# A change to a kernel

A Trainium2 kernel in raw Bass. Each change is traced through the code before it is run; then its result is given, and at the end why.

## The inputs

From the reference program:

~~~python
kernel_name = 'mk_metaformer_d1_conv_nhwc768_r2_ca2980'
~~~

The reference program's inputs, by name, type and shape:

~~~text
x: float32 [1, 48, 48, 384]
L0_conv_qkv_w: float32 [384, 1152]
L0_conv_qkv_b: float32 [1152]
L0_conv_proj_w: float32 [384, 384]
L0_conv_proj_b: float32 [384]
L0_conv_rel_pos_h: float32 [95, 32]
L0_conv_rel_pos_w: float32 [95, 32]
L0_ffn_Wg: float32 [384, 8]
L0_ffn_bg: float32 [8]
L0_ffn_W1: float32 [8, 384, 1536]
L0_ffn_b1: float32 [8, 1536]
L0_ffn_W2: float32 [8, 1536, 384]
L0_ffn_b2: float32 [8, 384]
~~~

## The kernel

This version passes the check below. Parts that the changes do not touch are left out, as marked.

~~~python
from contextlib import ExitStack
import concourse.bass as bass
from concourse import mybir
F32 = mybir.dt.float32
F32R = mybir.dt.float32r
ACT = mybir.ActivationFunctionType
ALU = mybir.AluOpType
AX = mybir.AxisListType
P = 128
SIDE = 48
S = SIDE * SIDE
C = 384
KC = C // P
HEADS = 12
HD = C // HEADS
TILES = S // P
TB = 384
# ... lines 18 to 26 left out
def phase_qkv(nc, x, qkv_w, qkv_b, qkv_b_t, qk_hi_d, qk_lo_d, v_d):
    GT = 6
    with ExitStack() as ctx:
        def sb(name, shape, dt=F32):
            return ctx.enter_context(nc.sbuf_tensor(name, shape, dt))
        def sem(name):
            return ctx.enter_context(nc.semaphore(name))
# ... lines 34 to 52 left out
        v_sb = sb("v_sb", [P, HEADS, TILES, VW], F32R)
# ... lines 54 to 71 left out
        lo_ok = sem("lo_ok")
# ... lines 73 to 81 left out
        def _(sp):
# ... lines 83 to 88 left out
            with sp.Fori(0, BLOCKS // 2) as i:
                for par in range(2):
                    blk = 2 * i + par
                    sp.wait_ge(hi_ok, OPB * blk + QK_TILES)
                    sp.wait_ge(lo_ok, OPB * blk + QK_TILES)
# ... lines 94 to 98 left out
            sp.wait_ge(lo_ok, OPB * BLOCKS)
            for h in range(HEADS):
# ... lines 101 to 103 left out
            sp.wait_ge(v_out, 16 * HEADS)
        @block.gpsimd
        def _(pool):
            for par in range(2):
                pool.sem_inc(st_out[par], 32)
# ... lines 109 to 114 left out
        def _(act):
# ... lines 116 to 120 left out
            with act.Fori(0, BLOCKS // 2) as i:
# ... lines 122 to 135 left out
        def _(dve):
            dve.sem_inc(vf_ok, TPB)
# ... lines 138 to 146 left out
            for g in range(TILES // GT):
# ... lines 148 to 162 left out
                if g == 0:
                    dve.wait_ge(w_hi_ok, 1)
                    dve.tensor_tensor(w_lo[:], w_raw[:], w_hi[:].bitcast(F32), ALU.subtract).then_inc(w_lo_ok, 1)
            with dve.Fori(0, BLOCKS // 2) as i:
                for par in range(2):
                    blk = 2 * i + par
                    for t in range(TPB):
                        tile = bass.ds(TPB * blk + t, 1)
                        last = dve.tensor_scalar(xn[par][:, t, :], x_sb[:, tile, :].rearrange("p a c -> p (a c)"),
                                                 mv[:, tile, 0:1].rearrange("p a c -> p (a c)"), rstd[:, tile],
                                                 ALU.subtract, ALU.mult)
                    last.then_inc(xn_ok, 1)
                    dve.wait_ge(xt_hi_ok, blk + 1)
                    dve.tensor_tensor(xt_lo[par][:], ps_t[:, :, 0:TB], xt_hi[par][:].bitcast(F32),
                                      ALU.subtract).then_inc(xt_lo_ok, 1)
                    for m in range(QK_TILES):
                        dve.wait_ge(hi_ok, OPB * blk + m + 1)
                        dve.scalar_tensor_tensor(qk_lo[par][:, m, :], ps_y[:, m % 3, 0:TB], b_qk[:, m:m + 1],
                                                 qk_hi[par][:, m, :].bitcast(F32), ALU.add, ALU.subtract).then_inc(lo_ok, 1)
# ... lines 182 to 184 left out
                    for t in range(TPB):
                        dve.wait_ge(hi_ok, OPB * blk + QK_TILES + t + 1)
                        tile = bass.ds(TPB * blk + t, 1)
                        dve.tensor_tensor(v_sb[:, :, tile, HD:2 * HD],
                                          v_f[:, t, :].rearrange("p (h a d) -> p h a d", a=1, d=HD),
                                          v_sb[:, :, tile, 0:HD].bitcast(F32), ALU.subtract).then_inc(lo_ok, 1)
        @block.tensor
        def _(pe):
            pe.wait_ge(ident_ok, 2)
            pe.wait_ge(w_lo_ok, 1)
            with pe.Fori(0, BLOCKS // 2) as i:
                for par in range(2):
# ... lines 197 to 205 left out
                    for m in range(QK_TILES):
                        if m < 3:
                            pe.wait_ge(vf_ok, TPB * blk + m + 1)
                        else:
                            pe.wait_ge(lo_ok, OPB * blk + m - 2)
# ... lines 211 to 216 left out
                    for t in range(TPB):
                        pe.wait_ge(lo_ok, OPB * blk + t + 4)
# ... lines 219 to 224 left out
def phase_rel(nc, rel_t, qk_hi_d, qk_lo_d, rel_hi_d, rel_lo_d):
    with ExitStack() as ctx:
        def sb(name, shape, dt=F32):
            return ctx.enter_context(nc.sbuf_tensor(name, shape, dt))
        def sem(name):
            return ctx.enter_context(nc.semaphore(name))
# ... lines 231 to 235 left out
        GROUPS = HEADS // HPT
# ... lines 237 to 255 left out
        def _(sp):
            for r in range(3):
                sp.dma_start(tab_raw[r * HD:(r + 1) * HD, :, :], rel_t.rearrange("a d n -> d a n")).then_inc(tab_in, 16)
            with sp.Fori(0, GROUPS) as g:
# ... lines 260 to 268 left out
                        sp.dma_start(d[bass.ds(g * HPT, HPT), a * SIDE:(a + 1) * SIDE, :].rearrange("h r n -> r h n"),
                                     o[a][:].bitcast(F32)).then_inc(r_out[a], 16)
            for a in range(2):
                sp.wait_ge(r_out[a], 32 + 32 * GROUPS)
        @block.gpsimd
        def _(pool):
            for a in range(2):
                pool.sem_inc(r_out[a], 32)
            pool.sem_inc(ps_ok, 1)
            pool.memset(neg_lo[:], 0.0).then_inc(mask_ok, 1)
            pool.wait_ge(mask_ok, 1)
            pool.memset(neg_lo[HD:2 * HD, :], -1.0).then_inc(mask_ok, 1)
        @block.tensor
        def _(pe):
            pe.wait_ge(tab_ok, 1)
            with pe.Fori(0, GROUPS) as g:
                pe.wait_ge(q_in, 48 * g + 48)
                for f in range(FILLS):
                    a, bank = f // (FILLS // 2), f % BANKS
                    pe.wait_ge(r_lo, FILLS * g + f + 1)
                    for n in range(CPB):
                        c = (f * CPB + n) % SIDE
                        own = slice(c, S, SIDE) if a == 0 else slice(c * SIDE, (c + 1) * SIDE)
                        last = pe.matmul(ps[0:SIDE, bank, n * NQ:(n + 1) * NQ],
                                         tab[:, a, SIDE - 1 - c:REL - c], q_sb[:, :, own], start=True, stop=True)
                    last.then_inc(ps_ok, 1)
        def places(o, f):
            c = f * CPB % SIDE
            v = o[:].rearrange("r h (y x) -> r h y x", x=SIDE)
            if f < FILLS // 2:
                return v[:, :, :, c:c + CPB].rearrange("r h y c -> r c h y")
            return v[:, :, c:c + CPB, :].rearrange("r h c x -> r c h x")
        def results(bank):
            return ps[0:SIDE, bank, 0:CPB * NQ].rearrange("r (c h y) -> r c h y", c=CPB, h=HPT)
        @block.scalar
        def _(act):
            act.wait_ge(tab_in, 48)
            act.copy(tab_hi[:], tab_raw[:]).then_inc(tab_hi_ok, 1)
            with act.Fori(0, GROUPS) as g:
                for f in range(FILLS):
                    a = f // (FILLS // 2)
                    if f % (FILLS // 2) == 0:
                        act.wait_ge(r_out[a], 32 * g + 32)
                    act.wait_ge(ps_ok, FILLS * g + f + 2)
                    act.copy(places(out_hi[a], f), results(f % BANKS)).then_inc(r_hi, 1)
        @block.vector
        def _(dve):
            dve.sem_inc(r_lo, BANKS)
            dve.wait_ge(mask_ok, 2)
            dve.wait_ge(tab_hi_ok, 1)
            dve.scalar_tensor_tensor(tab[:], tab_hi[:].bitcast(F32), neg_lo[0:K3, :], tab_raw[:], ALU.mult, ALU.add).then_inc(tab_ok, 1)
            with dve.Fori(0, GROUPS) as g:
                for f in range(FILLS):
                    a = f // (FILLS // 2)
                    dve.wait_ge(r_hi, FILLS * g + f + 1)
                    dve.tensor_tensor(places(out_lo[a], f), results(f % BANKS), places(out_hi[a], f).bitcast(F32),
                                      ALU.subtract).then_inc(r_lo, 1)
QB = 2 * TB
QBLOCKS = S // QB
VARIANTS = TILES // 3
# ... lines 329 to 335 stand in the diff
    with ExitStack() as ctx:
        def sb(name, shape, dt=F32):
            return ctx.enter_context(nc.sbuf_tensor(name, shape, dt))
        def sem(name):
            return ctx.enter_context(nc.semaphore(name))
        query_hi = [sb(f"query_hi{i}", [P, S], F32R) for i in range(2)]
        key_hi = [sb(f"key_hi{i}", [P, S], F32R) for i in range(2)]
        query_rest = [sb(f"query_rest{i}", [TOP, VARIANTS, QB], F32R) for i in range(QBLOCKS)]
        key_rest = [sb(f"key_rest{i}", [TOP, S], F32R) for i in range(2)]
        val = [sb(f"val{i}", [P, TILES, VW], F32R) for i in range(2)]
        p_hi = [sb(f"p_hi{i}", [P, 2, TB], F32R) for i in range(RING)]
        p_lo = [sb(f"p_lo{i}", [P, 2, TB], F32R) for i in range(RING)]
        p_f = [sb(f"p_f{i}", [P, 2, TB]) for i in range(2)]
        hot_hi = sb("hot_hi", [P, S])
        hot_rest = sb("hot_rest", [P, S])
        ident = sb("ident2", [P, P])
        mx = [sb(f"mx{i}", [P, 6, 3]) for i in range(QBLOCKS)]
        neg_m = [sb(f"neg_m{i}", [P, 6]) for i in range(QBLOCKS)]
        neg_mt = [sb(f"neg_mt{i}", [6, P], F32R) for i in range(QBLOCKS)]
        o_t = [sb(f"o_t{i}", [VW, 2, TB]) for i in range(2)]
        ps_s = ctx.enter_context(nc.psum_tensor("ps_s", [P, 4, 512], F32))
        ps_m = ctx.enter_context(nc.psum_tensor("ps_m", [P, 2, 512], F32))
        ps_o = ctx.enter_context(nc.psum_tensor("ps_o", [P, 2, 512], F32))
        hot_ok = sem("hot_ok")
        hot_hi_ok = sem("hot_hi_ok")
        hot_rest_ok = sem("hot_rest_ok")
        hi_in = [sem(f"hi_in{i}") for i in range(2)]
        kv_in = [sem(f"kv_in{i}") for i in range(2)]
        rest_in = [sem(f"rest_in{i}") for i in range(QBLOCKS)]
        m_out = sem("m_out")
# ... lines 366 to 372 stand in the diff
        neg_ok = sem("neg_ok")
        turned = sem("turned2")
        negt_ok = sem("negt_ok")
        acc_a = sem("acc_a")
        acc_d = sem("acc_d")
        ot_out = [sem(f"ot_out{i}") for i in range(2)]
        block = ctx.enter_context(nc.Block())
        loop_heads = HEADS - 2
        def chunk_at(h, par, k):
# ... lines 382 to 387 stand in the diff
            return None if b is None or (last and b < 2) else b
        @block.sync
        def _(sp):
            def load_hi(h, par):
                rows = bass.ds(h * HD, HD)
                krows = bass.ds(C + h * HD, HD)
                sp.dma_start(key_hi[par][0:HD, :].bitcast(F32), qk_hi_d[krows, :]).then_inc(hi_in[par], 16)
                sp.dma_start(query_hi[par][0:HD, :].bitcast(F32), qk_hi_d[rows, :]).then_inc(hi_in[par], 16)
                sp.dma_start(query_hi[par][HD:P, :].bitcast(F32), rel_hi_d[bass.ds(h, 1), :, :].rearrange("a r n -> (a r) n")).then_inc(hi_in[par], 16)
            def load_kv(h, par):
                krows = bass.ds(C + h * HD, HD)
                sp.dma_start(key_rest[par][0:HD, :].bitcast(F32), qk_hi_d[krows, :]).then_inc(kv_in[par], 16)
                sp.dma_start(key_rest[par][HD:2 * HD, :].bitcast(F32), qk_lo_d[krows, :]).then_inc(kv_in[par], 16)
                sp.dma_start(val[par][:].bitcast(F32).rearrange("p t w -> p (t w)"), v_d[bass.ds(h, 1), :, :].rearrange("a p n -> (a p) n")).then_inc(kv_in[par], 16)
            def load_rest(h, b):
                rows = bass.ds(h * HD, HD)
                dst = query_rest[b]
                cols = slice(b * QB, (b + 1) * QB)
                def shared(src):
                    return src.rearrange("r (a n) -> r a n", a=1).broadcast_to([src.shape[0], VARIANTS, QB])
                rel = rel_lo_d[bass.ds(h, 1), :, cols].rearrange("a r n -> (a r) n")
                sp.dma_start(dst[0:HD, :, :].bitcast(F32), shared(qk_lo_d[rows, cols])).then_inc(rest_in[b], 16)
                sp.dma_start(dst[HD:2 * HD, :, :].bitcast(F32), shared(qk_hi_d[rows, cols])).then_inc(rest_in[b], 16)
                sp.dma_start(dst[2 * HD:2 * HD + SIDE, :, :].bitcast(F32), shared(rel[0:SIDE, :])).then_inc(rest_in[b], 16)
                sp.dma_start(dst[2 * HD + SIDE:TOP - 1, :, :].bitcast(F32),
                             rel[SIDE:2 * SIDE, :].rearrange("(v r) n -> r v n", r=VROWS)).then_inc(rest_in[b], 16)
            def load_max(h, b):
                row = m_d[bass.ds(h, 1), b * QB:(b + 1) * QB]
                sp.wait_ge(negt_ok, QBLOCKS * h + b + 1)
                sp.dma_start(row.rearrange("a (t p) -> (a t) p", p=P), neg_mt[b][:].bitcast(F32)).then_inc(m_out, 16)
                sp.wait_ge(m_out, 16 * (QBLOCKS * h + b + 1))
                sp.dma_start(query_rest[b][TOP - 1:TOP, :, :].bitcast(F32),
                             row.rearrange("r (a n) -> r a n", a=1).broadcast_to([1, VARIANTS, QB])).then_inc(rest_in[b], 16)
            def store(h, par, b):
                g = (QBLOCKS * par + b) % 2
                sp.wait_ge(acc_a, QBLOCKS * h + b + 2)
                sp.wait_ge(acc_d, QBLOCKS * h + b + 2)
                sp.dma_start(ot_d[bass.ds(h, 1), :, b * QB:(b + 1) * QB].rearrange("a r n -> (a r) n"),
                             o_t[g][:].rearrange("r c n -> r (c n)")).then_inc(ot_out[g], 16)
            def head(h, par, last=False):
                if not last:
                    sp.wait_ge(s_ok, UNITS * h + LEAD)
                    load_hi(h + 1, 1 - par)
                load_max(h, 2)
                if not last:
                    sp.wait_ge(pv_ok, UNITS * h + RING)
                    load_kv(h + 1, 1 - par)
                for b in range(QBLOCKS):
                    if not last:
                        sp.wait_ge(s_ok, UNITS * h + TILES * (b + 1))
                        load_rest(h + 1, b)
                    store(h, par, b)
                    if not last and b < 2:
                        load_max(h + 1, b)
            sp.wait_ge(hot_hi_ok, 2)
            load_hi(0, 0)
            sp.wait_ge(hot_rest_ok, 2)
            load_kv(0, 0)
            for b in range(QBLOCKS):
                load_rest(0, b)
            for b in range(2):
                load_max(0, b)
            with sp.Fori(0, loop_heads // 2) as i:
                for par in range(2):
                    head(2 * i + par, par)
            head(HEADS - 2, 0)
            head(HEADS - 1, 1, last=True)
            for g in range(2):
                sp.wait_ge(ot_out[g], 16 + 16 * QBLOCKS * HEADS // 2)
        @block.gpsimd
        def _(pool):
            for g in range(2):
                pool.sem_inc(ot_out[g], 16)
            n = 0
            def made(ins):
                nonlocal n
                n += 1
                ins.then_inc(hot_ok, 1)
                pool.wait_ge(hot_ok, n)
            def fill_where(m, base, pattern):
                view = m[:].rearrange("p (y x) -> p y x", x=SIDE) if len(pattern) == 2 else m[:].rearrange("p (v y x) -> p v y x", y=VROWS, x=SIDE)
                made(pool.affine_select(out=view, in_=view, compare_op=ALU.not_equal, fill=1.0, base=base,
                                        pattern=pattern, channel_multiplier=1))
            made(pool.memset(hot_hi[:], 0.0))
            fill_where(hot_hi, -HD, [[0, SIDE], [-1, SIDE]])
            fill_where(hot_hi, -(HD + SIDE), [[-1, SIDE], [0, SIDE]])
            made(pool.memset(hot_rest[:], 0.0))
            fill_where(hot_rest, -2 * HD, [[0, SIDE], [-1, SIDE]])
            fill_where(hot_rest, -(2 * HD + SIDE), [[0, VARIANTS], [-1, VROWS], [0, SIDE]])
            fill_where(hot_rest, -(TOP - 1), [[0, SIDE], [0, SIDE]])
# ... lines 478 to 483 stand in the diff
                tile = slice(s // 3 * P, (s // 3 + 1) * P)
                for c in range(2):
                    keys = slice(s % 3 * QB + c * TB, s % 3 * QB + (c + 1) * TB)
                    last = pe.matmul(ps[:, c, 0:TB], query_hi[tp][:, tile], key_hi[tp][:, keys], start=True, stop=True)
                last.then_inc(mm_ok, 1)
            def scores(n, par, idx, turn=None):
                b, j = idx // TILES, idx % TILES
                bank = 2 * (idx % 2)
                pe.wait_ge(f_ok, n + 1)
                if turn is not None:
                    pe.transpose(ps_s[0:6, bank, TB:TB + P], neg_m[turn][:], ident[:])
                for c in range(2):
                    pe.matmul(ps_s[:, bank + c, 0:TB], key_hi[par][:, j * P:(j + 1) * P],
                              query_hi[par][:, b * QB + c * TB:b * QB + (c + 1) * TB], start=True, stop=False)
                for c in range(2):
# ... lines 499 to 507 stand in the diff
                                         start=(j == 0 and part is p_hi), stop=(j == TILES - 1 and part is p_lo))
                last.then_inc(pv_ok, 1)
            def head(h, par, last=False):
                for k in range(UNITS):
                    up, idx = unit_at(par, k)
                    if not (last and up != par):
                        turn = turned_at(k, last)
                        if idx == 0:
                            pe.wait_ge(kv_in[up], 48 * ((h + 1) // 2 + 1) if isinstance(h, int) else 48 * (h0 + 1 + par))
                        if idx % TILES == 0:
                            pe.wait_ge(rest_in[idx // TILES], 80 * (h + 1 + (up != par)))
                        if turn is not None:
                            pe.wait_ge(neg_ok, QBLOCKS * (h + (turn < 2)) + turn + 1)
                        scores(UNITS * h + k + LEAD, up, idx, turn)
                    tp, s = chunk_at(h, par, k)
                    if not (last and tp != par):
                        if s == 0:
                            pe.wait_ge(hi_in[tp], 48 * ((h + 1) // 2 + 1) if isinstance(h, int) else 48 * (h0 + 1 + par))
                        pe.wait_ge(mx_ok, UNITS * (h + 1) + k - SHIFT)
                        chunk(tp, s, ps_m)
# ... lines 528 to 534 stand in the diff
                if s >= 3:
                    pe.wait_ge(mx_ok, s - 2)
                chunk(0, s, spare[s % 3])
                for b in range(2):
                    if s == TILES * (b + 1) + 3:
                        if b == 0:
                            pe.wait_ge(hot_ok, 9)
                        pe.wait_ge(neg_ok, b + 1)
                        pe.transpose(ps_o[0:6, b, 0:P], neg_m[b][:], ident[:]).then_inc(turned, 1)
            pe.wait_ge(mx_ok, UNITS - SHIFT)
            pe.wait_ge(kv_in[0], 48)
            pe.wait_ge(rest_in[0], 80)
            for idx in range(LEAD):
                scores(idx, 0, idx)
            pe.wait_ge(negt_ok, 2)
            with pe.Fori(0, loop_heads // 2) as h0:
                for par in range(2):
                    head(2 * h0 + par, par)
            head(HEADS - 2, 0)
# ... lines 554 to 573 stand in the diff
                        act.wait_ge(pv_ok, UNITS * h + k + 1 + RING)
                        act.wait_ge(ot_out[g], out_count(h, par, b))
                        act.copy(o_t[g][:, 0, :], ps_o[0:VW, 0, 0:TB]).then_inc(acc_a, 1)
            def out_count(h, par, b):
                return 16 * ((QBLOCKS * par + b) // 2) + 16 * QBLOCKS * half(h, par) + 16
            def half(h, par):
                return (h - par) // 2 if isinstance(h, int) else h0
            act.wait_ge(hot_ok, 3)
            for i in range(2):
                act.copy(key_hi[i][:], hot_hi[:]).then_inc(hot_hi_ok, 1)
            act.sem_inc(acc_a, 1)
            act.sem_inc(f_ok, 2)
            for b in range(2):
                act.wait_ge(turned, b + 1)
                act.copy(neg_mt[b][:], ps_o[0:6, b, 0:P]).then_inc(negt_ok, 1)
            for idx in range(LEAD):
                exps(idx, 0, idx)
            with act.Fori(0, loop_heads // 2) as h0:
                for par in range(2):
                    head(2 * h0 + par, par)
            head(HEADS - 2, 0)
            head(HEADS - 1, 1, last=True)
        @block.vector
        def _(dve):
            def reduce(count, s, ps):
                dve.wait_ge(mm_ok, count + 1)
                dve.tensor_reduce(mx[s // TILES][:, s // 3 % 6, s % 3:s % 3 + 1], ps[:, :, 0:TB], AX.XY, ALU.max).then_inc(mx_ok, 1)
# ... lines 601 to 618 stand in the diff
                        dve.wait_ge(pv_ok, UNITS * h + k + 1 + RING)
                        dve.wait_ge(ot_out[g], out_count(h, par, b))
                        dve.tensor_copy(o_t[g][:, 1, :], ps_o[0:VW, 1, 0:TB]).then_inc(acc_d, 1)
            def out_count(h, par, b):
                return 16 * ((QBLOCKS * par + b) // 2) + 16 * QBLOCKS * half(h, par) + 16
# ... lines 624 to 630 stand in the diff
                dve.tensor_copy(key_rest[i][:], hot_rest[0:TOP, :]).then_inc(hot_rest_ok, 1)
# ... lines 632 to 638 stand in the diff
            head(HEADS - 2, 0)
            head(HEADS - 1, 1, last=True)
EXPERTS = 8
TOP_K = 2
FF = 4 * C
QUARTERS = 4
FQ = FF // QUARTERS
FC = FQ // P
def phase_proj(nc, x, ot_d, proj_w, proj_b, gate_w, gate_b, x1, xt_hi, xt_lo, comb):
    with ExitStack() as ctx:
        def sb(name, shape, dt=F32):
            return ctx.enter_context(nc.sbuf_tensor(name, shape, dt))
        def sem(name):
            return ctx.enter_context(nc.semaphore(name))
        oh = sb("oh", [P, KC, S])
        ol = sb("ol", [P, KC, S])
        rsum = sb("rsum", [HEADS, S])
        spread = sb("spread", [HEADS, KC, P])
        o_f = [sb(f"o_f{i}", [P, KC, TB]) for i in range(2)]
        o_hi = [sb(f"o_hi{i}", [P, KC, TB], F32R) for i in range(2)]
        o_lo = [sb(f"o_lo{i}", [P, KC, TB], F32R) for i in range(2)]
        w_raw = sb("pw_raw", [P, KC, C])
        w_hi = sb("pw_hi", [P, KC, C], F32R)
        w_lo = sb("pw_lo", [P, KC, C], F32R)
        g_raw = sb("g_raw", [P, KC, EXPERTS])
        g_hi = sb("g_hi", [P, KC, EXPERTS], F32R)
        g_lo = sb("g_lo", [P, KC, EXPERTS], F32R)
        g_b = sb("g_b", [EXPERTS, 1])
        p_b = sb("p_b", [P, C])
        ident = sb("ident3", [P, P])
        stats = sb("stats2", [P, TILES, 6])
        mv = sb("mv2", [P, TILES, 2])
        veps = sb("veps2", [P, TILES])
        root = sb("root2", [P, TILES])
        rstd = sb("rstd2", [P, TILES])
        nt = sb("nt2", [P, TILES])
        xn = [sb(f"xnn{i}", [P, TPB, C]) for i in range(2)]
        logit_t = rsum[0:EXPERTS, :]
        gate = sb("gate", [P, TILES, EXPERTS])
        gate_e = sb("gate_e", [P, TILES, EXPERTS])
        beats = sb("beats", [P, EXPERTS, TILES, EXPERTS])
        rank = sb("rank", [P, TILES, EXPERTS])
        top = sb("top", [P, TILES])
        ps_r = ctx.enter_context(nc.psum_tensor("ps_r", [P, KC, 512], F32))
        ps_y = ctx.enter_context(nc.psum_tensor("ps_y2", [P, TPB, 512], F32))
        ps_g = ctx.enter_context(nc.psum_tensor("ps_g", [P, 2, 512], F32))
        ps_t = [ps_r, ps_y]
        o_in = sem("o_in")
        x_in = sem("x_in2")
        w_in = sem("w_in2")
        const_ok = sem("const_ok")
        w_hi_ok = sem("w_hi_ok2")
        w_lo_ok = sem("w_lo_ok2")
        x_ok = sem("x_ok")
        o_sum = sem("o_sum")
        r_ok = sem("r_ok")
        spread_ok = sem("spread_ok")
        of_ok = sem("of_ok")
        ohi_ok = sem("ohi_ok")
# ... lines 698 to 714 left out
        def _(sp):
# ... lines 716 to 723 left out
            sp.wait_ge(o_in, 16 * (2 * HEADS + 1))
        @block.gpsimd
        def _(pool):
# ... lines 727 to 737 left out
            pool.wait_ge(o_in, 16 * (2 * HEADS + 1))
            with pool.Fori(0, BLOCKS) as b:
# ... lines 740 to 742 left out
        def _(pe):
# ... lines 744 to 751 left out
            with pe.Fori(0, BLOCKS // 2) as i:
# ... lines 753 to 769 left out
            with pe.Fori(0, BLOCKS // 2) as i:
# ... lines 771 to 773 left out
                for par in range(2):
# ... lines 775 to 778 left out
                    for n, (w, v) in enumerate([(g_hi, xt_hi), (g_lo, xt_hi), (g_hi, xt_lo)]):
# ... lines 780 to 789 left out
        def _(act):
# ... lines 791 to 798 left out
            with act.Fori(0, BLOCKS // 2) as i:
# ... lines 800 to 805 left out
            with act.Fori(0, BLOCKS // 2) as i:
# ... lines 807 to 816 left out
        def _(dve):
# ... lines 818 to 822 left out
            dve.sem_inc(x1_ok, TPB)
            dve.sem_inc(of_ok, 1)
            dve.sem_inc(lt_ok, 2)
# ... lines 826 to 830 left out
            dve.tensor_tensor(w_lo[:], w_raw[:], w_hi[:].bitcast(F32), ALU.subtract).then_inc(w_lo_ok, 1)
            dve.tensor_tensor(g_lo[:], g_raw[:], g_hi[:].bitcast(F32), ALU.subtract).then_inc(w_lo_ok, 1)
            dve.wait_ge(o_in, 16 * (2 * HEADS + 1))
# ... lines 834 to 840 left out
            with dve.Fori(0, BLOCKS // 2) as i:
                for par in range(2):
                    normalised(i, par)
                for par in range(2):
                    dve.wait_ge(ohi_ok, 2 * i + par + 1)
                    dve.tensor_tensor(o_lo[par][:], o_f[par][:], o_hi[par][:].bitcast(F32), ALU.subtract).then_inc(olo_ok, 1)
# ... lines 847 to 867 left out
            with dve.Fori(0, BLOCKS // 2) as i:
                for par in range(2):
                    blk = 2 * i + par
                    for t in range(TPB):
                        tile = bass.ds(TPB * blk + t, 1)
                        last = dve.tensor_scalar(xn[par][:, t, :], x1[:, tile, :].rearrange("p a c -> p (a c)"),
                                                 mv[:, tile, 0:1].rearrange("p a c -> p (a c)"), rstd[:, tile],
                                                 ALU.subtract, ALU.mult)
                    last.then_inc(xn_ok, 1)
                for par in range(2):
# ... lines 878 to 880 left out
                    dve.tensor_tensor(xt_lo[:, :, cols], ps_t[par][:, :, 0:TB], xt_hi[:, :, cols].bitcast(F32),
                                      ALU.subtract).then_inc(tlo_ok, 1)
# ... lines 883 to 888 left out
            dve.tensor_tensor(gate[:], logits, over(top[:]), ALU.subtract).then_inc(e_in, 1)
# ... lines 890 to 902 left out
def phase_experts(nc, w1_u, b1_t, w2_u, b2, out, x1, xt_hi, xt_lo, comb):
    with ExitStack() as ctx:
        def sb(name, shape, dt=F32):
            return ctx.enter_context(nc.sbuf_tensor(name, shape, dt))
        def sem(name):
            return ctx.enter_context(nc.semaphore(name))
        WN = KC * FQ
        w1_raw = [sb(f"w1_raw{i}", [P, KC, FQ]) for i in range(2)]
        w2_raw = [sb(f"w2_raw{i}", [P, FC, C]) for i in range(2)]
        w1_hi = [sb(f"w1_hi{i}", [P, KC, FQ], F32R) for i in range(2)]
        w1_lo = [sb(f"w1_lo{i}", [P, KC, FQ], F32R) for i in range(2)]
        w2_hi = [sb(f"w2_hi{i}", [P, FC, C], F32R) for i in range(2)]
        w2_lo = [sb(f"w2_lo{i}", [P, FC, C], F32R) for i in range(2)]
        h_f = sb("h_f", [P, FC, TB])
        h_hi = [sb(f"h_hi{i}", [P, FC, TB], F32R) for i in range(2)]
        h_lo = [sb(f"h_lo{i}", [P, FC, TB], F32R) for i in range(2)]
        b1_sb = sb("b1_sb", [P, EXPERTS * FF // P])
        b2_sb = sb("b2_sb", [P, EXPERTS * C])
        ps_h = ctx.enter_context(nc.psum_tensor("ps_h", [P, FC, 512], F32))
# ... lines 922 to 929 left out
        g_f = sem("g_f_ok")
        g_lo = sem("g_lo_ok")
# ... lines 932 to 936 left out
        UNITS_E = EXPERTS * QUARTERS
        CB2 = C // QUARTERS
        OUT_CREDIT = TILES + 1
        @block.sync
        def _(sp):
            sp.dma_start(b1_sb[:], b1_t).then_inc(b_in, 16)
            sp.dma_start(b2_sb[:], b2.rearrange("(a e) n -> a (e n)", a=1).broadcast_to([P, EXPERTS * C])).then_inc(b_in, 16)
            with sp.Fori(0, UNITS_E // 2) as i:
                for par in range(2):
                    u = 2 * i + par
                    sp.wait_ge(w_ok, u + 1)
                    sp.dma_start(w1_raw[par][:].rearrange("p k n -> p (k n)"), w1_u[bass.ds(u, 1), :, :].rearrange("a p n -> (a p) n")).then_inc(raw_in[par], 16)
                    sp.dma_start(w2_raw[par][:].rearrange("p k n -> p (k n)"), w2_u[bass.ds(u, 1), :, :].rearrange("a p n -> (a p) n")).then_inc(raw_in[par], 16)
            sp.wait_ge(y_free, TPB + UNITS_E * TILES)
            sp.wait_ge(b2_ok, UNITS_E * TILES)
            sp.dma_start(out.rearrange("(t p) c -> p t c", p=P), x1[:]).then_inc(done, 16)
            sp.wait_ge(done, 16)
        @block.gpsimd
        def _(pool):
            pool.sem_inc(w_ok, 2)
            with pool.Fori(0, UNITS_E // 2) as i:
                for par in range(2):
                    u = 2 * i + par
                    pool.wait_ge(raw_in[par], 32 * i + 32)
                    pool.wait_ge(y_ok, TILES * u - TILES + OUT_CREDIT)
                    pool.sem_inc(split_go, 1)
                    pool.tensor_copy(w1_hi[par][:], w1_raw[par][:]).then_inc(w_hi_ok, 1)
                    pool.tensor_copy(w2_hi[par][:], w2_raw[par][:]).then_inc(w_hi_ok, 1)
                    pool.wait_ge(w_hi_ok, 4 * i + 2 * par + 2)
                    pool.tensor_tensor(w1_lo[par][:], w1_raw[par][:], w1_hi[par][:].bitcast(F32), ALU.subtract)
                    pool.tensor_tensor(w2_lo[par][:], w2_raw[par][:], w2_hi[par][:].bitcast(F32), ALU.subtract).then_inc(w_ok, 1)
        @block.tensor
        def _(pe):
            with pe.Fori(0, UNITS_E // 2) as i:
                for w in range(2):
                    with pe.Fori(0, BLOCKS // 2) as j:
                        pe.wait_ge(w_ok, 2 * i + w + 3)
                        for par in range(2):
                            blk = 2 * j + par
                            n = (2 * i + w) * BLOCKS + blk
                            cols = bass.ds(blk * TB, TB)
                            for f in range(FC):
                                pe.wait_ge(g_f, FC * n + f + 1)
                                cut = slice(f * P, (f + 1) * P)
                                for m, (wt, v) in enumerate([(w1_hi, xt_hi), (w1_lo, xt_hi), (w1_hi, xt_lo)]):
                                    for k in range(KC):
                                        last = pe.matmul(ps_h[:, f, 0:TB], wt[w][:, k, cut], v[:, k, cols],
                                                         start=(m + k == 0), stop=(m == 2 and k == KC - 1))
                                last.then_inc(h_ok, 1)
                            for f in range(FC):
                                pe.wait_ge(g_lo, FC * n + f + 1 + FC)
                                for t in range(TPB):
                                    if f == 0:
                                        pe.wait_ge(y_free, TPB * n + t + 1)
                                    cut = slice(t * P, (t + 1) * P)
                                    for m, (v, wt) in enumerate([(h_hi, w2_hi), (h_hi, w2_lo), (h_lo, w2_hi)]):
                                        last = pe.matmul(ps_o[:, t, 0:C], v[par][:, f, cut], wt[w][:, f, :],
                                                         start=(m + f == 0), stop=(m == 2 and f == FC - 1))
                                    if f == FC - 1:
# ... lines 996 to 1003 stand in the diff
                        n = u * BLOCKS + 2 * j + par
                        act.wait_ge(y_ok, TPB * n - TPB + OUT_CREDIT)
                        for f in range(FC):
                            bias = b1_sb[:, bass.ds(FC * u + f, 1)]
                            act.wait_ge(h_ok, FC * n + f + 1)
                            act.activation(h_hi[par][:, f, :], ps_h[:, f, 0:TB], ACT.Gelu, bias=bias).then_inc(g_hi, 1)
                            act.wait_ge(g_lo, FC * n + f + 1)
                            act.activation(h_f[:, f, :], ps_h[:, f, 0:TB], ACT.Gelu, bias=bias).then_inc(g_f, 1)
        @block.vector
        def _(dve):
            dve.sem_inc(g_lo, FC)
            dve.sem_inc(y_ok, OUT_CREDIT)
            dve.sem_inc(y_free, TPB)
            dve.wait_ge(b_in, 32)
            with dve.Fori(0, EXPERTS) as e:
                with dve.Fori(0, QUARTERS) as q:
                    with dve.Fori(0, BLOCKS // 2) as j:
# ... lines 1021 to 1035 stand in the diff
                                weight = comb[:].rearrange("p e t -> p (e t)")[:, bass.ds(e * TILES + TPB * blk + t, 1)]
                                dve.wait_ge(y_ok, TPB * n + t + 1 + OUT_CREDIT)
                                dve.scalar_tensor_tensor(row, ps_o[:, t, 0:C], weight, row, ALU.mult, ALU.add).then_inc(y_free, 1)
def program(nc, x, qkv_w, qkv_b, qkv_b_t, proj_w, proj_b, rel_t, gate_w, gate_b, w1_u, b1_t, w2_u, b2, out):
    def dram(name, shape):
        return nc.dram_tensor(name, shape, F32).ap()
    nc.disable_value_cache = True
    qk_hi_d = dram("qk_hi_d", [2 * C, S])
    qk_lo_d = dram("qk_lo_d", [2 * C, S])
    v_d = dram("v_d", [HEADS, P, TILES * VW])
    rel_hi_d = dram("rel_hi_d", [HEADS, 2 * SIDE, S])
    rel_lo_d = dram("rel_lo_d", [HEADS, 2 * SIDE, S])
    m_d = dram("m_d", [HEADS, S])
    ot_d = dram("ot_d", [HEADS, VW, S])
    phase_qkv(nc, x, qkv_w, qkv_b, qkv_b_t, qk_hi_d, qk_lo_d, v_d)
    phase_rel(nc, rel_t, qk_hi_d, qk_lo_d, rel_hi_d, rel_lo_d)
    phase_attention(nc, qk_hi_d, qk_lo_d, rel_hi_d, rel_lo_d, v_d, m_d, ot_d)
    with ExitStack() as ctx:
        x1 = ctx.enter_context(nc.sbuf_tensor("x1", [P, TILES, C], F32))
        xt_hi = ctx.enter_context(nc.sbuf_tensor("xt_hi", [P, KC, S], F32R))
        xt_lo = ctx.enter_context(nc.sbuf_tensor("xt_lo", [P, KC, S], F32R))
        comb = ctx.enter_context(nc.sbuf_tensor("comb", [P, EXPERTS, TILES], F32))
        phase_proj(nc, x, ot_d, proj_w, proj_b, gate_w, gate_b, x1, xt_hi, xt_lo, comb)
        phase_experts(nc, w1_u, b1_t, w2_u, b2, out, x1, xt_hi, xt_lo, comb)
def kernel(**inputs):
    import numpy as np
    import concourse.bacc as bacc
    from concourse.bass_utils import run_bass_kernel_spmd
    a = {k: np.asarray(v) for k, v in inputs.items()}
    laid = {
        "x": a["x"].reshape(S, C),
        "qkv_w": a["L0_conv_qkv_w"],
        "qkv_b": a["L0_conv_qkv_b"],
        "qkv_b_t": a["L0_conv_qkv_b"].reshape(-1, P).T,
        "proj_w": a["L0_conv_proj_w"],
        "proj_b": a["L0_conv_proj_b"],
        "rel_t": np.stack([a["L0_conv_rel_pos_w"][::-1].T, a["L0_conv_rel_pos_h"][::-1].T]),
        "gate_w": a["L0_ffn_Wg"],
        "gate_b": a["L0_ffn_bg"],
        "w1_u": a["L0_ffn_W1"].reshape(EXPERTS, KC, P, QUARTERS, FQ).transpose(0, 3, 2, 1, 4).reshape(-1, P, KC * FQ),
        "b1_t": a["L0_ffn_b1"].reshape(-1, P).T,
        "w2_u": a["L0_ffn_W2"].reshape(EXPERTS * QUARTERS, FC, P, C).transpose(0, 2, 1, 3).reshape(-1, P, FC * C),
        "b2": a["L0_ffn_b2"],
    }
    laid = {k: np.ascontiguousarray(v) for k, v in laid.items()}
    nc = bacc.Bacc("TRN2", target_bir_lowering=False, num_devices=1)
    aps = {k: nc.dram_tensor(k, v.shape, mybir.dt.from_np(v.dtype), kind="ExternalInput").ap() for k, v in laid.items()}
    out = nc.dram_tensor("out", (S, C), F32, kind="ExternalOutput").ap()
    program(nc, **aps, out=out)
    r = run_bass_kernel_spmd(nc, [laid], core_ids=[0])
    return r.results[0]["out"].reshape(a["x"].shape)
~~~

## The check

Each version is built for the chip and then run in the instruction-level simulator with its race detector on. The run must end, and the outputs must be finite and agree with the reference within bounds. A version can fail by a data race, a semaphore race, a deadlock, NaN or inf, wrong values, a read of memory that it has not written, or a refusal by the build. The simulator fills memory that was never written with NaN and refuses most reads of bytes that still belong to an earlier tile.

## Change 1, to the kernel above

~~~diff
--- before.py
+++ after.py
@@ -329,7 +329,8 @@
 VROWS = SIDE // VARIANTS
 TOP = 2 * HD + SIDE + VROWS + 1
 UNITS = QBLOCKS * TILES
-LEAD = 2
+LEAD = 3
+POOL_EVERY = 6
 SHIFT = 4
 RING = 4
 def phase_attention(nc, qk_hi_d, qk_lo_d, rel_hi_d, rel_lo_d, v_d, m_d, ot_d):
@@ -366,7 +367,8 @@
         s_ok = sem("s_ok")
         hi_ok = sem("p_hi_ok")
         f_ok = sem("f_ok")
-        lo_ok = sem("p_lo_ok")
+        lo_dve = sem("p_lo_dve")
+        lo_pool = sem("p_lo_pool")
         pv_ok = sem("pv_ok")
         mm_ok = sem("mm_ok")
         mx_ok = sem("mx_ok")
@@ -382,6 +384,15 @@
             return (par, UNITS - SHIFT + k) if k < SHIFT else (1 - par, k - SHIFT)
         def unit_at(par, k):
             return (par, k + LEAD) if k + LEAD < UNITS else (1 - par, k + LEAD - UNITS)
+        def lo_done(h, idx):
+            if idx % POOL_EVERY == POOL_EVERY - 1:
+                return lo_pool, UNITS // POOL_EVERY * h + idx // POOL_EVERY + 1
+            return lo_dve, (UNITS - UNITS // POOL_EVERY) * h + idx - idx // POOL_EVERY + 1
+        def low(engine, n, par, idx):
+            r = (2 * par + idx) % RING
+            engine.wait_ge(f_ok, n + 3)
+            engine.tensor_tensor(p_lo[r][:], p_f[idx % 2][:], p_hi[r][:].bitcast(F32),
+                                 ALU.subtract).then_inc(lo_done(0, idx)[0], 1)
         turn_at = {TILES + SHIFT + 2: 0, 2 * TILES + SHIFT + 2: 1, SHIFT + 2: 2}
         def turned_at(k, last):
             b = turn_at.get(k)
@@ -478,6 +489,12 @@
             made(pool.memset(ident[:], 0.0))
             made(pool.affine_select(out=ident[:], in_=ident[:], compare_op=ALU.not_equal, fill=1.0, base=0,
                                     pattern=[[-1, P]], channel_multiplier=1))
+            def head(h, par):
+                for idx in range(POOL_EVERY - 1, UNITS, POOL_EVERY):
+                    low(pool, UNITS * h + idx, par, idx)
+            with pool.Fori(0, HEADS // 2) as h0:
+                for par in range(2):
+                    head(2 * h0 + par, par)
         @block.tensor
         def _(pe):
             def chunk(tp, s, ps):
@@ -499,9 +516,9 @@
                     last = pe.matmul(ps_s[:, bank + c, 0:TB], key_rest[par][:, j * P:(j + 1) * P],
                                      query_rest[b][:, j // 3, c * TB:(c + 1) * TB], start=False, stop=True)
                 last.then_inc(s_ok, 1)
-            def pv(n, par, idx):
+            def pv(h, par, idx):
                 j, r = idx % TILES, (2 * par + idx) % RING
-                pe.wait_ge(lo_ok, n + 3)
+                pe.wait_ge(*lo_done(h, idx))
                 for part in (p_hi, p_lo):
                     for c in range(2):
                         last = pe.matmul(ps_o[0:VW, c, 0:TB], val[par][:, j, :], part[r][:, c, :],
@@ -528,7 +545,7 @@
                     if k % TILES == 0:
                         pe.wait_ge(acc_a, QBLOCKS * h + k // TILES + 1)
                         pe.wait_ge(acc_d, QBLOCKS * h + k // TILES + 1)
-                    pv(UNITS * h + k, par, k)
+                    pv(h, par, k)
             pe.wait_ge(hi_in[0], 48)
             spare = [ps_m, ps_s[:, 0:2, :], ps_s[:, 2:4, :]]
             for s in range(UNITS - SHIFT):
@@ -554,20 +571,22 @@
             head(HEADS - 1, 1, last=True)
         @block.scalar
         def _(act):
-            def exps(n, par, idx, turn=None):
+            def exps(h, par, idx, turn=None):
+                n = UNITS * h + idx
                 bank, r = 2 * (idx % 2), (2 * par + idx) % RING
                 act.wait_ge(s_ok, n + 1)
                 act.wait_ge(pv_ok, n + 1)
                 act.activation(p_hi[r][:], ps_s[:, bank:bank + 2, 0:TB], ACT.Exp).then_inc(hi_ok, 1)
                 if turn is not None:
                     act.copy(neg_mt[turn][:], ps_s[0:6, bank, TB:TB + P]).then_inc(negt_ok, 1)
-                act.wait_ge(lo_ok, n + 1)
+                if not (isinstance(h, int) and UNITS * h + idx < 2):
+                    act.wait_ge(*(lo_done(h, idx - 2) if idx >= 2 else lo_done(h - 1, idx - 2 + UNITS)))
                 act.activation(p_f[idx % 2][:], ps_s[:, bank:bank + 2, 0:TB], ACT.Exp).then_inc(f_ok, 1)
             def head(h, par, last=False):
                 for k in range(UNITS):
                     up, idx = unit_at(par, k)
                     if not (last and up != par):
-                        exps(UNITS * h + k + LEAD, up, idx, turned_at(k, last))
+                        exps(h + (up != par), up, idx, turned_at(k, last))
                     if k % TILES == TILES - 1:
                         b = k // TILES
                         g = (QBLOCKS * par + b) % 2
@@ -601,18 +620,14 @@
                 if s % TILES == TILES - 1:
                     dve.wait_ge(mx_ok, count + 1)
                     dve.tensor_reduce(neg_m[s // TILES][:], mx[s // TILES][:], AX.X, ALU.max, negate=True).then_inc(neg_ok, 1)
-            def low(n, par, idx):
-                r = (2 * par + idx) % RING
-                dve.wait_ge(f_ok, n + 3)
-                dve.tensor_tensor(p_lo[r][:], p_f[idx % 2][:], p_hi[r][:].bitcast(F32), ALU.subtract).then_inc(lo_ok, 1)
             def head(h, par, last=False):
                 for k in range(UNITS):
                     tp, s = chunk_at(h, par, k)
                     if not (last and tp != par):
                         reduce(UNITS * (h + 1) + k - SHIFT, s, ps_m)
                     up, idx = unit_at(par, k)
-                    if not (last and up != par):
-                        low(UNITS * h + k + LEAD, up, idx)
+                    if not (last and up != par) and idx % POOL_EVERY < POOL_EVERY - 1:
+                        low(dve, UNITS * h + k + LEAD, up, idx)
                     if k % TILES == TILES - 1:
                         b = k // TILES
                         g = (QBLOCKS * par + b) % 2
@@ -624,7 +639,6 @@
             def half(h, par):
                 return (h - par) // 2 if isinstance(h, int) else h0
             dve.sem_inc(acc_d, 1)
-            dve.sem_inc(lo_ok, 2)
             dve.sem_inc(pv_ok, RING)
             dve.wait_ge(hot_ok, 7)
             for i in range(2):
@@ -632,7 +646,8 @@
             for s in range(UNITS - SHIFT):
                 reduce(s, s, [ps_m, ps_s[:, 0:2, :], ps_s[:, 2:4, :]][s % 3])
             for idx in range(LEAD):
-                low(idx, 0, idx)
+                if idx % POOL_EVERY < POOL_EVERY - 1:
+                    low(dve, idx, 0, idx)
             with dve.Fori(0, loop_heads // 2) as h0:
                 for par in range(2):
                     head(2 * h0 + par, par)
@@ -996,8 +1011,8 @@
                                         last.then_inc(y_ok, 1)
         @block.scalar
         def _(act):
-            act.sem_inc(g_f, FC)
             act.wait_ge(b_in, 32)
+            act.activation(h_f[:, 0, 0:1], b1_sb[:, 0:1], ACT.Gelu).then_inc(g_f, FC)
             with act.Fori(0, UNITS_E) as u:
                 with act.Fori(0, BLOCKS // 2) as j:
                     for par in range(2):
@@ -1021,15 +1036,15 @@
                         for par in range(2):
                             blk = 2 * j + par
                             n = e * (QUARTERS * BLOCKS) + q * BLOCKS + blk
+                            for f in range(FC):
+                                dve.wait_ge(g_f, FC * n + f + 1 + FC)
+                                dve.tensor_tensor(h_lo[par][:, f, :], h_f[:, f, :], h_hi[par][:, f, :].bitcast(F32),
+                                                  ALU.subtract).then_inc(g_lo, 1)
                             for t in range(TPB):
                                 part = x1[:, bass.ds(TPB * blk + t, 1), bass.ds(q * CB2, CB2)].rearrange("p a c -> p (a c)")
                                 weight = comb[:].rearrange("p e t -> p (e t)")[:, bass.ds(e * TILES + TPB * blk + t, 1)]
                                 dve.scalar_tensor_tensor(part, b2_sb[:, bass.ds(e * C + q * CB2, CB2)], weight, part,
                                                          ALU.mult, ALU.add).then_inc(b2_ok, 1)
-                            for f in range(FC):
-                                dve.wait_ge(g_f, FC * n + f + 1 + FC)
-                                dve.tensor_tensor(h_lo[par][:, f, :], h_f[:, f, :], h_hi[par][:, f, :].bitcast(F32),
-                                                  ALU.subtract).then_inc(g_lo, 1)
                             dve.wait_ge(b2_ok, TPB * n + TPB)
                             for t in range(TPB):
                                 row = x1[:, bass.ds(TPB * blk + t, 1), :].rearrange("p a c -> p (a c)")
~~~

### Trace

**1. Hunks, in order.**
- Constants: `LEAD` 2→3, new `POOL_EVERY = 6`; `UNITS` = 3·18 = 54, `RING` and `SHIFT` stay 4.
- Semaphores: `lo_ok` of the attention phase becomes `lo_dve` and `lo_pool`.
- `lo_done` and a shared `low(engine, ...)` touch `p_f[2]`, `p_hi[4]`, `p_lo[4]` and `f_ok`.
- Pool: a loop over all heads runs `low` for idx 5, 11, ..., 53.
- PE: `pv` takes `h` and waits on `lo_done`.
- ACT: `exps` takes `h`; the `p_f` reuse wait becomes `lo_done` of two units earlier.
- DVE: local `low` and the credit `sem_inc(lo_ok, 2)` go; idx % 6 == 5 is skipped.
- Experts, ACT: the credit on `g_f` is carried by a one-column Gelu into `h_f`.
- Experts, DVE: the `h_lo` loop moves in front of the `b2` loop.

**2. Counts of `lo_done`.** DVE makes 54 − 9 = 45 per head, Pool 9. Head 0: idx 0 → `lo_dve` 1, idx 4 → 5, idx 5 → `lo_pool` 1, idx 6 → 6−1+1 = 6 on `lo_dve`, idx 52 → 52−8+1 = 45, idx 53 → `lo_pool` 9. Head 1 idx 0 → 46. Each equals the ordinal of that unit on its engine, with one incrementing engine per semaphore. No credit is folded in, so the removed `sem_inc(lo_ok, 2)` has no remaining partner. The attention lines contain no other `lo_ok`; the uses in the QKV phase are its own semaphore.

**3. Does ACT overwrite `p_f` while a subtraction reads it?** `exps` at n writes `p_f[idx % 2]`; 54 is even, so the parity continues over heads. It waits for unit n−2: idx 3 waits `lo_dve` 2; idx 7 waits `lo_pool` 1; idx 0 of head h+1 gives `lo_done(h, 52)`, idx 1 gives `lo_done(h, 53)`, a Pool count of 9h+9. Units 0 and 1 of head 0 have no predecessor and skip the wait. In the prologue idx 2 waits `lo_dve` 1. In a symbolic loop h is not an int, but idx 0 and 1 appear only at k = 51, 52 with h+1, so the wait is wanted. Closed.

**4. The four-slot rings.** r = (2·par + idx) % 4, and 54 % 4 = 2, so slots follow n % 4. `exps` at n waits `pv_ok` n+1; DVE gives 4, so PE must have finished `pv` 0..n−4, the last reader of slot r. That `pv` itself waited `lo_done(n−4)`, hence the reader of `p_hi[r]` on Pool or DVE was done too. `low` waits `f_ok` n+3: two credits plus n+1 exponentials, so unit n is written and the same `pv_ok` wait stands before it. A `p_lo` slot passing from Pool (n = 5) to DVE (n = 9) is ordered through pv 5, ACT, `f_ok`. Closed for both rings.

**5. Can a `pv_ok` wait be met by two different increments?** The DVE credit of 4 precedes its first `low`; PE's first `pv` waits `lo_dve` 1, made by that `low`. So every PE increment comes after the credit. The lost `lo_ok` ordering is replaced here.

**6. Prologue with `LEAD` 3.** `scores(2)` reuses banks 0 and 1 and waits `f_ok` 3, which is exponential 0 complete. That needs `s_ok` 1, from `scores(0)`, and `pv_ok` 1, from the credit. DVE runs its 50 reduces first, and PE passes `mx_ok` 50 before the scores. `rest_in[0]` 80 needs `load_max(0, 0)` on `negt_ok` 1, which ACT gives before its `exps`. No cycle.

**7. Steady state, step k.** PE runs `scores(k+3)`, the chunk, `pv(k)`. The score waits for exponential k+1, which needs pv k−3 and low k−1. ACT's exponential k+3 needs pv k−1 and low k+1. DVE reduces chunk k, then does low k+3 unless Pool owns it. Every dependence points to an earlier step or an earlier item of the step. At k = 17 ACT and DVE wait for pv 17 after unit 20's work, and unit 20 needs only pv 16. PE's pv 18 waits for both copies; `scores(21)` before it needs exponential 19 only. Could Pool stall? Unit 5 waits only on `f_ok` 8, which ACT reaches without Pool. Closed.

**8. Loads against the earlier lead.** Next-head idx 0 now falls at k = 51: `kv_in` is loaded after the previous head's `pv`, and the maximum row of block 0 was turned at k = 24. idx 18 is at k = 15, with its row turned at k = 42 of the head before. idx 36 is at k = 33, with its row turned at k = 6. `load_hi` waits `s_ok` 54h+3, reached by the score at k = 53 of head h−1 (or the prologue), after all of head h−1's own scores. Its chunks ended at k = 3. `turned_at(k)` pairs the same k in PE and ACT, so the bank from idx % 2 matches. In the last head k stops at 50, idx 53; Pool runs h 0..11 and makes 108 increments, all with an exponential behind them.

**9. Is the Pool operand form legal?** All three operands are SBUF tensors on 128 partitions, so the GpSimd ban on PSUM is not met. The experts phase has `pool.tensor_tensor` with F32R output and a bitcast input in the same form. The Trainium skill's GPSIMD page warns that consecutive Pool instructions do not synchronise the Q7 cores; here each core reads its own 16 partitions, written by ACT, behind `f_ok`. Pool's `hot` writes are each waited by `made`. Sharing ports with DVE costs time only.

**10. The Gelu credit.** FC = 384/128 = 3. It reads `b1_sb[:, 0:1]` after `b_in` 32 and writes `h_f[:, 0, 0:1]`. Could this write collide with the real one? PE's first wait, `g_f` 1, is met by it; then `h_ok` returns to ACT, so the real write follows completion. DVE first waits `g_f` 4, so it never takes the placeholder as data. All `g_f` increments are from ACT, and the credit still totals 3. `then_inc(g_f, FC)` on a compute instruction adds 3; the Trainium skill's overview lists compute increments as 1, while `sem_inc` in the passing code adds larger amounts as separate instructions. Whether the builder accepts 3 on an activation is not shown by a printed line; it remains the residual risk, not a found fault.

**11. The moved `h_lo` loop.** For n it waits `g_f` 3n+f+4. ACT behind it needs `h_ok`, and `y_ok` 3n−3+19, meaning all outputs of n−2, so `h_lo[par]` is free. None of these needs the `b2` additions of n. The order is now `h_lo`, `b2`, `wait_ge(b2_ok, 3n+3)`, row updates. Does `b2` at n meet an unfinished row update? Its tiles were last updated at n−6; DVE's `y_ok` wait at n−1 was reached by PE only after `y_free` for rows of n−2. The row updates of n still follow the `b2_ok` wait. Arithmetic order on x1 is unchanged.

**12. Weighing.** No race, count mismatch or cycle was found. The riskiest new access is Pool reading `p_f` and `p_hi` while ACT refills them; `act.wait_ge(*(lo_done(h, idx - 2) ...))` and PE's `pe.wait_ge(*lo_done(h, idx))` before `pv_ok` close it. The increment of 3 on an activation leaves a small chance of refusal. The forecast is a pass.

Verdict before the run: it passes the check (chance of passing: 88 in 100).

### Result

The version deadlocked.

~~~text
DeadlockException: Deadlock detected!
simulate(): machine quiescent with 16 timeline(s) still parked — deadlock:
  Core 0: ACT waits for PE, PE waits for ACT.
  The program has branches, so an instruction said to be still to come may never run.
  Core 0: ACT is stuck at I-9217 (EventSemaphore, just before kernel.py:579): s_ok (Sem144) is 3 and must be >= 56. PE I-3951 (Matmult, kernel.py:516) would add 1, but comes 3 instructions after I-3948, where PE is stuck; 212 more instructions would add to it.
  Core 0: PE is stuck at I-3948 (Matmult, kernel.py:513): f_ok (Sem146) is 3 and must be >= 4. ACT I-9220 (Activation, kernel.py:584) would add 1, but comes 2 instructions after I-9217, where ACT is stuck; 214 mo
~~~

## Trying a fix

ACT wants `s_ok` 56 and sees 3; PE wants `f_ok` 4 and sees 3. The change gave `exps` a head as first argument, with `n = UNITS * h + idx`, but left the prologue call `exps(idx, 0, idx)`. With `idx` 0, n is 0 and exponential 0 lifts `f_ok` from its credit of 2 to 3. With `idx` 1, n is 54 + 1 = 55, so the wait is for 56. PE has issued scores 0 to 2, hence `s_ok` 3; score 3 needs `f_ok` 4, from exponential 1. The new signature set it off; the message is cut after "214 mo". A repair must pass head 0 for all three prologue units. Changing the call is right, since the call in `head` already passes heads. The printed `pv` and `low` calls match their signatures.

~~~diff
--- before.py
+++ after.py
@@ -607,5 +607,5 @@
                 act.copy(neg_mt[b][:], ps_o[0:6, b, 0:P]).then_inc(negt_ok, 1)
             for idx in range(LEAD):
-                exps(idx, 0, idx)
+                exps(0, 0, idx)
             with act.Fori(0, loop_heads // 2) as h0:
                 for par in range(2):
~~~

With head 0 the prologue waits for `s_ok` 1, 2, 3 and `pv_ok` 1, 2, 3; units 0 and 1 skip the reuse wait and unit 2 waits for `lo_dve` 1. Exponential 1 then gives `f_ok` 4 and releases score 3. No new space or count is added. The deadlock hid the Pool subtractions and the later experts phase, where `then_inc(g_f, FC)` adds 3 from a Gelu; both count correctly in the code, so a pass is likely. Chance of passing: 85 in 100.

The patched version passed the check.

The patched version ran to its end and agreed with the reference within bounds, which confirms the cause; it was not run on a chip. The patch cures the fault: the prologue waits for the scores of units 0, 1 and 2. It gives up no overlap and no part of the change. The pass covers the Pool subtractions, the Gelu credit and the moved `h_lo` loop only together, so none is proven alone.

## Why change 1 failed

The rule that decides the case comes from the code: a wait must be reachable by increments that do not themselves depend on it. Before the change the first argument of `exps` was the unit number, so passing `idx` in the prologue named the right unit. A chip would hang too (not run); the Trainium skill's page on debugging hangs names unsatisfiable semaphore waits as a usual cause.

The trace in hindsight. The forecast was wrong. Step 1 noted "`exps` takes `h`", but no step visited the prologue call `exps(idx, 0, idx)`.

Step 3 is false where it says "In the prologue idx 2 waits `lo_dve` 1". With h = 2 that line asks for `lo_done(2, 0)`, which is `lo_dve` 91, behind a first wait for `s_ok` 111. Its claim that units 0 and 1 of head 0 skip the wait fails for idx 1: the call passes head 1, 54·1 + 1 is not below 2, and it would wait for `lo_done(0, 53)`, `lo_pool` 9.

Step 6 took n = idx for the prologue exponentials, and its "No cycle" is false. Steps 4 and 7 rest on the same numbering; step 7 is false where it says that ACT reaches `f_ok` 8 without Pool. The unchanged call is printed in the kernel after the `negt_ok` copies, and the new signature in the diff, so reading was enough to find the mismatch.

The residual risk in step 10, adding `FC` on an activation, also stands in the patched version. The build and the simulator took it; it was not run on a chip.

To carry over. When a change gives a helper's positional parameter a new meaning, as here from unit number to head, substitute numbers at every call, including unchanged prologue calls, beyond index 0, where both meanings agree.
